# A change to a kernel

A Trainium2 kernel in raw Bass. Each change is traced through the code before it is run; then its result is given, and at the end why.

## The inputs

From the reference program:

~~~python
kernel_name = 'mk_vit_tower_d1_tok_img1024_r4_f1b3a9'
~~~

The reference program's inputs, by name, type and shape:

~~~text
x: float32 [32, 3, 96, 96]
L0_tok_W: float32 [256, 768]
L0_tok_b: float32 [256]
L0_tok_class_token: float32 [1, 1, 256]
L0_tok_pos_embedding: float32 [1, 37, 256]
L0_attn_ln1_w: float32 [256]
L0_attn_ln1_b: float32 [256]
L0_attn_q_w: float32 [256, 256]
L0_attn_q_b: float32 [256]
L0_attn_k_w: float32 [256, 256]
L0_attn_k_b: float32 [256]
L0_attn_v_w: float32 [256, 256]
L0_attn_v_b: float32 [256]
L0_attn_o_w: float32 [256, 256]
L0_attn_o_b: float32 [256]
L0_attn_ln2_w: float32 [256]
L0_attn_ln2_b: float32 [256]
L0_attn_fc_w: float32 [1024, 256]
L0_attn_fc_b: float32 [1024]
L0_attn_proj_w: float32 [256, 1024]
L0_attn_proj_b: float32 [256]
L0_ffn_gate_w: float32 [16, 256]
L0_ffn_Wg: float32 [16, 1024, 256]
L0_ffn_Wu: float32 [16, 1024, 256]
L0_ffn_Wd: float32 [16, 256, 1024]
L0_ffn_Sg: float32 [512, 256]
L0_ffn_Su: float32 [512, 256]
L0_ffn_Sd: float32 [256, 512]
~~~

## The kernel

This version passes the check below. Parts that the changes do not touch are left out, as marked.

~~~python
from contextlib import ExitStack
import numpy as np
import concourse.bass as bass
from concourse import mybir
P = 128
IMAGES, GRID, PATCH_K = 32, 36, 768
SEQ = GRID + 1
T = IMAGES * SEQ
TILES = -(-T // P)
TP = TILES * P
D = 256
KC = D // P
TKC = PATCH_K // P
H, HD = 16, 16
HH = H // 2
MLP = 1024
MC = MLP // P
E = 16
C = int(T * 2.0 / E)
HC = C // 2
SH = 512
SC = SH // P
ROW = D + E
BASE = SEQ + 2
BITS = 30
NOWHERE = 4096.0
PAIRS = MC // 2
WGU = 2 * KC * MLP
WEX = WGU + MC * D
EPS = 1e-5
COL_LN1W, COL_LN1B, COL_LN2W, COL_LN2B, COL_FCB = 0, 2, 4, 6, 8
COLS = 16
B_QKV, B_O, B_PROJ, BIASES = 0, 3 * D, 4 * D, 5 * D
PARTS = (0, 32, 64)
BP = PARTS[-1] + 1
K_ID, K_TRI = 0, P
K_CHUNK = 2 * P
K_PART = K_CHUNK + TILES * E
K_LIM = K_PART + TILES * E
K_IOTA = K_LIM + TILES * E
KCOLS = K_IOTA + HC
# ... lines 42 to 45 left out
ALU = mybir.AluOpType
ACT = mybir.ActivationFunctionType
AX = mybir.AxisListType.X
class Step:
    def __init__(self, i, c):
        self.i, self.c, self.par = i, c, c % 2
    @property
    def n(self):
        return self.i * 2 + self.c
    @property
    def half(self):
        return self.i + self.c // 2
    def off(self, k):
        return Step(self.i, self.c + k)
    def times(self, per, plus):
        return self.i * (2 * per) + (self.c * per + plus)
def vit_tower(nc, patches, sel, wtok, base, wqkv, bias, wo, wfc, wproj, cols, gate,
              wsh, wsd, wex, consts, out):
    with ExitStack() as ctx:
        def sb(name, shape, dt=F32):
            return ctx.enter_context(nc.sbuf_tensor(name, shape, dt))
        def sem(name):
            return ctx.enter_context(nc.semaphore(name))
        bank = [ctx.enter_context(nc.psum_tensor(f"bank{n}", [P, 512], F32)) for n in range(8)]
        ps_tok, ps_tr, ps_qk, ps_v, ps_o = bank[0], bank[1], bank[2], bank[3], bank[4]
        ps_fc, ps_proj = (bank[5], bank[6]), bank[7]
        ps_num = bank[0][:, D:D + HH * HD]
        ps_xn, ps_y = bank[3][:, D:2 * D], bank[7][:, D:2 * D]
        ps_logit, ps_count, ps_prefix, ps_slot = bank[0], bank[1], bank[0], bank[1][:, E:5 * E]
        ps_shared = (bank[2], bank[3], bank[5], bank[6])
        ps_sd = [bank[b][:, h * D:(h + 1) * D] for b in (4, 7, 5, 6) for h in range(2)]
        ps_gate, ps_up, ps_down = (bank[2], bank[5]), (bank[3], bank[6]), (bank[4], bank[7])
        ps_xt, ps_ot = bank[0], bank[1]
        rows = nc.dram_tensor("token_rows", (TP, ROW), F32).ap()
        kst = sb("kst", [P, KCOLS])
        ident = kst[:, K_ID:K_ID + P]
        colc = sb("colc", [P, COLS])
        nhalf = sb("nhalf", [P, 1])
        tri_b = sb("tri_b", [P, P], BF16)
        ones_b = sb("ones_b", [P, P], BF16)
        wtok_s = sb("wtok_s", [P, TKC, D])
        base_s = sb("base_s", [BASE, D])
        wqkv_s = sb("wqkv_s", [P, KC, 3 * D])
        bias_s = sb("bias_s", [BP, BIASES], BF16)
        wo_s = sb("wo_s", [P, KC, D])
        wfc_s = sb("wfc_s", [P, KC, MLP])
        wproj_s = sb("wproj_s", [P, MC, D])
        gate_s = sb("gate_s", [P, KC, E])
        wsh_s = sb("wsh_s", [P, KC, 2 * SH])
        wsd_s = sb("wsd_s", [P, SC, D])
        wex_s = [sb(f"wex_s{b}", [P, WEX]) for b in range(2)]
        patch_s = [sb(f"patch_s{b}", [P, TKC, P]) for b in range(2)]
        sel_s = [sb(f"sel_s{b}", [BASE, P]) for b in range(2)]
        h_all = sb("h_all", [P, TILES, D])
        x_all = sb("x_all", [P, TILES, D])
        hx = sb("hx", [P, D])
        stats = sb("stats", [P, 3, 6])
        mv = sb("mv", [P, 3, 2])
        tmp = sb("tmp", [P, 6])
        rstd = sb("rstd", [P, 4])
        xh = [sb(f"xh{b}", [P, D]) for b in range(2)]
        x2 = [sb(f"x2{b}", [P, D]) for b in range(2)]
        y_s = [sb(f"y_s{b}", [P, D]) for b in range(2)]
        xnT = sb("xnT", [P, KC, P])
        x2T = sb("x2T", [P, KC, P])
        attnT = sb("attnT", [P, KC, P])
        hidT = sb("hidT", [P, MC, P])
        neg = sb("neg", [P, 2 * D])
        expo = sb("expo", [P, 2 * D])
        qk = [sb(f"qk{b}", [P, 2 * D]) for b in range(2)]
        vx = [sb(f"vx{b}", [P, HD, H]) for b in range(2)]
        scratch = sb("scratch", [P, SC * TP])
        prod = [scratch[:, g * HH * D:(g + 1) * HH * D] for g in range(2)]
        raw, rest = (scratch[0:BP, x * BIASES:(x + 1) * BIASES] for x in range(2))
        qkt = sb("qkt", [P, H, H])
        num = sb("num", [P, HH, HD])
        den = sb("den", [P, H])
        rden = sb("rden", [P, H])
        attn = sb("attn", [P, D])
        yT = sb("yT", [P, KC, TP])
        mx = sb("mx", [P, TILES])
        score = sb("score", [P, TILES, E])
        sums = sb("sums", [P, TILES])
        cand = sb("cand", [P, E], I32)
        flip = sb("flip", [P, E], I32)
        cmp = sb("cmp", [P, TILES, E], BF16)
        ge = sb("ge", [P, TILES, 2, E], BF16)
        gef = sb("gef", [P, 2, TILES, E])
        pos = sb("pos", [P, TILES, E])
        pos2 = sb("pos2", [P, TILES, E])
        cgt = sb("cgt", [P, E])
        onehot = [sb(f"onehot{b}", [P, TILES, 2, HC], BF16) for b in range(2)]
        digits = sb("digits", [P, TILES, E, 4], BF16)
        slotf = sb("slotf", [HC, E, 4])
        warm = sb("warm", [1, 1])
        slot = sb("slot", [HC, E, 2], U32)
        gel_sh = sb("gel_sh", [P, 512])
        hshT = scratch[:].rearrange("p (m t) -> p m t", m=SC)
        o_init = [sb(f"o_init{b}", [P, D]) for b in range(2)]
        slot_g = [sb(f"slot_g{b}_{k}", [HC, 1], U32) for b in range(2) for k in range(2)]
        slot_s = [sb(f"slot_s{b}_{k}", [HC, 1], U32) for b in range(2) for k in range(2)]
        weight = [sb(f"weight{b}_{k}", [HC, 1]) for b in range(2) for k in range(2)]
        xg = [sb(f"xg{b}_{k}", [HC, ROW]) for b in range(2) for k in range(2)]
        taken = 0
        def part(n):
            nonlocal taken
            taken += n
            assert taken <= SC * TP
            return scratch[:, taken - n:taken]
        xgT = [part(KC * C).rearrange("p (k c) -> p k c", k=KC) for _ in range(2)]
        gel = [part(2 * C) for _ in range(2)]
        hexT = part(MC * C).rearrange("p (m c) -> p m c", m=MC)
        eoT = part(KC * C).rearrange("p (k c) -> p k c", k=KC)
        eo = [part(D)[0:HC] for _ in range(4)]
        w_in = {n: sem(f"in_{n}") for n in ("bias", "consts", "tok", "qkv", "o", "fc", "proj", "moe")}
        patch_in = [sem(f"patch_in{b}") for b in range(2)]
        gu_in = [sem(f"gu_in{b}") for b in range(2)]
        dn_in = [sem(f"dn_in{b}") for b in range(2)]
        y_out = [sem(f"y_out{b}") for b in range(2)]
        score_out = sem("score_out")
        init_out = [sem(f"init_out{b}") for b in range(2)]
        ones_made, casts_made, bias_made = sem("ones_made"), sem("casts_made"), sem("bias_made")
        tok_done, h_copied = sem("tok_done"), sem("h_copied")
        a_stats, a_rstd, x0_made, xh_made = sem("a_stats"), sem("a_rstd"), sem("x0_made"), sem("xh_made")
        xh_turned, xnT_made = sem("xh_turned"), sem("xnT_made")
        qk_done, v_done, neg_made, exp_made, v_made = sem("qk_done"), sem("v_done"), sem("neg_made"), sem("exp_made"), sem("v_made")
        qk_made, attn_made = sem("qk_made"), sem("attn_made")
        prod_made, num_done = sem("prod_made"), sem("num_done")
        attn_turned, attnT_made, o_done = sem("attn_turned"), sem("attnT_made"), sem("o_done")
        x1_made, c_stats, c_rstd, x2_made = sem("x1_made"), sem("c_stats"), sem("c_rstd"), sem("x2_made")
        x2_turned, x2T_made = sem("x2_turned"), sem("x2T_made")
        fc_done, hid_made = sem("fc_done"), sem("hid_made")
        proj_done, hx_made, h2_made = sem("proj_done"), sem("hx_made"), sem("h2_made")
        f_stats, f_rstd, y_made = sem("f_stats"), sem("f_rstd"), sem("y_made")
        y_turned, yT_made = sem("y_turned"), sem("yT_made")
        v_passed, p_passed = sem("v_passed"), sem("p_passed")
        v_chain, p_chain = sem("v_chain"), sem("p_chain")
        logits_done, centred, exps_made, scores_made = sem("logits_done"), sem("centred"), sem("exps_made"), sem("scores_made")
        cmp_made, counted = sem("cmp_made"), sem("counted")
        split_made, prefixed = sem("split_made"), sem("prefixed")
        digits_made, hot_made, slots_done, slots_made = sem("digits_made"), sem("hot_made"), sem("slots_done"), sem("slots_made")
        sgu_done, sgel_made, shid_made = sem("sgu_done"), sem("sgel_made"), sem("shid_made")
        sd_done, init_made = sem("sd_done"), sem("init_made")
        slot_copied = sem("slot_copied")
        row_in = [sem(f"row_in{b}") for b in range(2)]
        x_turned, xgT_made = sem("x_turned"), sem("xgT_made")
        egu_done, egel_made, ehid_made = sem("egu_done"), sem("egel_made"), sem("ehid_made")
        down_done, eoT_made, e_turned, eo_made = sem("down_done"), sem("eoT_made"), sem("e_turned"), sem("eo_made")
        scattered, weight_made = sem("scattered"), sem("weight_made")
        block = ctx.enter_context(nc.Block())
        SPAN = 2 * P
        SHARED = [(lo, m) for lo in range(0, TP, SPAN) for m in range(SC)]
        EARLY = 3
        FILL = [4 * (len(SHARED) - EARLY) * r // BITS for r in range(BITS + 1)]
        HIDE = {r: [j for j in range(EARLY, len(SHARED))
                    if min(q for q in range(BITS) if FILL[q + 1] >= 4 * (j - EARLY + 1)) + 2 == r]
                for r in range(BITS + 2)}
        @block.sync
        def _(sp):
            def load_patch(s):
                sp.dma_start(patch_s[s.par][:], patches[s.n]).then_inc(patch_in[s.par], 16)
                sp.dma_start(sel_s[s.par][:], sel[s.n]).then_inc(patch_in[s.par], 16)
            load_patch(Step(0, 0))
            sp.dma_start(wtok_s[:], wtok).then_inc(w_in["tok"], 16)
            sp.dma_start(base_s[:], base).then_inc(w_in["tok"], 16)
            load_patch(Step(0, 1))
            sp.dma_start(wo_s[:], wo).then_inc(w_in["o"], 16)
            sp.dma_start(wfc_s[:], wfc).then_inc(w_in["fc"], 16)
            sp.dma_start(wproj_s[:], wproj).then_inc(w_in["proj"], 16)
            def load_gu(s, e):
                sp.dma_start(wex_s[s.par][:, 0:WGU], wex[e, :, 0:WGU]).then_inc(gu_in[s.par], 16)
            def load_dn(s, e):
                sp.dma_start(wex_s[s.par][:, WGU:WEX], wex[e, :, WGU:WEX]).then_inc(dn_in[s.par], 16)
            def store_y(s):
                sp.wait_ge(y_made, s.times(1, 1))
                sp.dma_start(rows[bass.ds(s.n * P, P), 0:D], y_s[s.par][:]).then_inc(y_out[s.par], 16)
            def next_patch(s):
                sp.wait_ge(tok_done, s.times(1, -1))
                load_patch(s)
# ... lines 225 to 253 left out
        def _(gp):
            gp.memset(bias_s[:], 0.0)
            gp.memset(nhalf[:], -0.5)
            gp.memset(ones_b[:], 1.0)
            gp.memset(warm[:], 0.0).then_inc(ones_made, 1)
            gp.wait_ge(ones_made, 1)
            def inverse_root(k, var, base_count):
                gp.sem_inc(p_passed, 1)
                gp.tensor_scalar(tmp[:, k:k + 1], var, EPS, None, ALU.add).then_inc(p_chain, 1)
                gp.wait_ge(p_chain, base_count(1))
                return gp.tensor_tensor(rstd[:, k:k + 1], tmp[:, k:k + 1], nhalf[:], ALU.pow)
            def norm_c(s, at):
                gp.wait_ge(c_stats, s.times(1, 1))
                inverse_root(1, mv[:, 1, 1:2], at).then_inc(c_rstd, 1)
            def norm_a(s, at):
                gp.wait_ge(a_stats, s.times(1, 1))
                gp.wait_ge(xh_made, s.times(1, 0))
                inverse_root(0, mv[:, 0, 1:2], at).then_inc(p_chain, 1)
                gp.wait_ge(p_chain, at(2))
                gp.tensor_tensor(tmp[:, 4:5], rstd[:, 0:1], rstd[:, 0:1], ALU.mult).then_inc(p_chain, 1)
                gp.wait_ge(p_chain, at(3))
                gp.tensor_tensor(tmp[:, 5:6], tmp[:, 4:5], mv[:, 0, 1:2], ALU.mult).then_inc(p_chain, 1)
                gp.wait_ge(p_chain, at(4))
                inverse_root(3, tmp[:, 5:6], lambda k: at(4 + k)).then_inc(a_rstd, 1)
            def norm_f(s, at):
                gp.wait_ge(f_stats, s.times(1, 1))
                inverse_root(2, mv[:, 2, 1:2], at).then_inc(f_rstd, 1)
            def sum_hx(s):
                gp.wait_ge(x1_made, s.times(1, 1))
                gp.wait_ge(h2_made, s.times(1, 0))
                gp.tensor_tensor(hx[:], h_all[:, s.n, :], x_all[:, s.n, :], ALU.add).then_inc(hx_made, 1)
            for t in range(3):
                norm_a(Step(0, t), lambda k, t=t: 5 * t + k)
            def turn(s):
                at = lambda k: s.times(7, 8 + k)
                norm_c(s.off(-1), at)
                sum_hx(s.off(-1))
                norm_a(s.off(2), lambda k: at(1 + k))
                norm_f(s.off(-1), lambda k: at(6 + k))
            with gp.Fori(0, 3) as i:
                turn(Step(i, 1))
                turn(Step(i, 2))
            turn(Step(0, 7))
            count = 8 + 7 * 8
            for c in (TILES - 2, TILES - 1, TILES):
                s = Step(0, c - 1)
                norm_c(s, lambda k: count + k)
                sum_hx(s)
                norm_f(s, lambda k: count + 1 + k)
                count += 2
            def gather(s, first):
                gp.wait_ge(slot_copied, s.times(2, 2))
                if not first:
                    gp.wait_ge(x_turned, s.times(1, -1))
                    gp.wait_ge(weight_made, s.times(2, -2))
                for k in range(2):
                    b = 2 * s.par + k
                    gp.sem_inc(p_passed, 1)
                    gp.indirect_dma_start(xg[b][:], None, rows, bass.IndirectOffsetOnAxis(slot_g[b][:], 0))\
                      .then_inc(row_in[s.par], 16)
            def scatter(s):
                gp.wait_ge(eo_made, s.times(2, 2))
                for k in range(2):
                    b = 2 * s.par + k
                    if k or not (isinstance(s.n, int) and s.n == 0):
                        gp.wait_ge(scattered, s.times(32, 16 * k))
                    gp.sem_inc(p_passed, 1)
                    gp.indirect_dma_start(out, bass.IndirectOffsetOnAxis(slot_s[b][:], 0), eo[b], None,
                                          compute_op=ALU.add).then_inc(scattered, 16)
            for b in range(2):
                gp.wait_ge(y_out[b], 16 * TILES // 2)
            gp.wait_ge(score_out, 16)
            gather(Step(0, 0), True)
            gather(Step(0, 1), True)
            for b in range(2):
                gp.wait_ge(init_out[b], 16 * TILES // 2)
            with gp.Fori(0, E // 2 - 1) as i:
                for u in (1, 2):
                    gather(Step(i, u + 1), False)
                    scatter(Step(i, u - 1))
            scatter(Step(0, E - 2))
            scatter(Step(0, E - 1))
            gp.wait_ge(scattered, 32 * E)
        @block.scalar
        def _(act):
            for q in PARTS:
                act.dma_start(raw[q:q + 1, :], bias).then_inc(w_in["bias"], 16)
            act.dma_start(kst[:], consts).then_inc(w_in["consts"], 16)
            act.dma_start(colc[:], cols).then_inc(w_in["consts"], 16)
            act.dma_start(wqkv_s[:], wqkv).then_inc(w_in["qkv"], 16)
            def copy_h(s):
                act.wait_ge(tok_done, s.times(1, 1))
                act.activation(h_all[:, s.n, :], ps_tok[:, 0:D], ACT.Copy).then_inc(h_copied, 1)
            def scale_xh(s):
                act.wait_ge(x0_made, s.times(1, 1))
                act.activation(xh[s.par][:], x_all[:, s.n, :], ACT.Copy, scale=rstd[:, 3:4]).then_inc(xh_made, 1)
            def affine(dst, src, w, b):
                for k in range(KC):
                    last = act.activation(dst[:, k, :], src[:, k * P:(k + 1) * P], ACT.Identity,
                                          scale=colc[:, w + k:w + k + 1], bias=colc[:, b + k:b + k + 1])
                return last
            def turn_xn(s):
                act.wait_ge(xh_turned, s.times(1, 1))
                affine(xnT, ps_xn, COL_LN1W, COL_LN1B).then_inc(xnT_made, 1)
            def parts_qk(s):
                act.wait_ge(qk_done, s.times(1, 1))
                act.wait_ge(qk_made, s.times(1, 0))
                act.activation(neg[:], ps_qk[:], ACT.Relu, scale=-1.0).then_inc(neg_made, 1)
                act.wait_ge(neg_made, s.times(1, 1))
                act.activation(expo[:], neg[:], ACT.Exp, scale=-1.0).then_inc(exp_made, 1)
            def copy_v(s):
                act.wait_ge(v_done, s.times(1, 1))
                act.activation(vx[s.par][:].rearrange("p e h -> p (e h)"), ps_v[:, 0:D], ACT.Copy).then_inc(v_made, 1)
            def turn_attn(s):
                act.wait_ge(attn_turned, s.times(1, 1))
                act.activation(attnT[:].rearrange("p k t -> p (k t)"), ps_tr[:, 0:D], ACT.Copy).then_inc(attnT_made, 1)
            def turn_x2(s):
                act.wait_ge(x2_turned, s.times(1, 1))
                affine(x2T, ps_tr, COL_LN2W, COL_LN2B).then_inc(x2T_made, 1)
            def gelu(s):
                for g in range(2):
                    act.wait_ge(fc_done, s.times(2, g + 1))
                    for k in range(4):
                        m = 4 * g + k
                        last = act.activation(hidT[:, m, :], ps_fc[g][:, k * P:(k + 1) * P], ACT.Gelu,
                                              bias=colc[:, COL_FCB + m:COL_FCB + m + 1])
                    last.then_inc(hid_made, 1)
            def turn_y(s):
                act.wait_ge(y_turned, s.times(1, 1))
                act.activation(yT[:, :, bass.ds(s.n * P, P)], ps_y.rearrange("p (k t) -> p k t", k=KC),
                               ACT.Copy).then_inc(yT_made, 1)
            act.wait_ge(w_in["consts"], 32)
            copy_h(Step(0, 0))
            scale_xh(Step(0, 0))
            copy_h(Step(0, 1))
            turn_xn(Step(0, 0))
            parts_qk(Step(0, 0))
            copy_v(Step(0, 0))
            scale_xh(Step(0, 1))
            def turn(s, prev, nxt, third):
                if nxt:
                    turn_xn(s.off(1))
                if prev:
                    turn_attn(s.off(-1))
                if nxt:
                    parts_qk(s.off(1))
                    copy_v(s.off(1))
                if prev:
                    turn_x2(s.off(-1))
                if third:
                    copy_h(s.off(2))
                if prev:
                    gelu(s.off(-1))
                if third:
                    scale_xh(s.off(2))
                if prev:
                    turn_y(s.off(-1))
            def gelu_shared(j):
                act.wait_ge(sgu_done, j + 1)
                if j >= 2:
                    act.wait_ge(shid_made, j - 1)
                act.activation(gel_sh[:, (j % 2) * SPAN:(j % 2 + 1) * SPAN], ps_shared[j % 4][:, 0:SPAN],
                               ACT.Gelu).then_inc(sgel_made, 1)
            turn(Step(0, 0), False, True, True)
            with act.Fori(0, 3) as i:
                turn(Step(i, 1), True, True, True)
                turn(Step(i, 2), True, True, True)
            turn(Step(0, 7), True, True, True)
            turn(Step(0, 8), True, True, False)
            turn(Step(0, 9), True, False, False)
            s9 = Step(0, TILES - 1)
            turn_attn(s9)
            gelu_shared(0)
            gelu_shared(1)
            turn_x2(s9)
            gelu(s9)
            gelu_shared(2)
            act.activation(warm[:], warm[:], ACT.Exp)
            turn_y(s9)
            act.wait_ge(centred, 1)
            act.activation(score[:], score[:], ACT.Exp).then_inc(exps_made, 1)
            for j in range(EARLY, len(SHARED)):
                gelu_shared(j)
            def turn_x(s):
                act.wait_ge(x_turned, s.times(1, 1))
                act.activation(xgT[s.par].rearrange("p k c -> p (k c)"), ps_xt[:, 0:KC * C],
                               ACT.Copy).then_inc(xgT_made, 1)
            def gelu_e(s, p):
                act.wait_ge(egu_done, s.times(PAIRS, p + 1))
                act.activation(gel[p % 2], ps_gate[p % 2][:, 0:2 * C], ACT.Gelu).then_inc(egel_made, 1)
            def copy_eoT(s):
                act.wait_ge(down_done, s.times(1, 1))
                for k in range(KC):
                    last = act.activation(eoT[:, k, :], ps_down[k][:, 0:C], ACT.Copy)
                last.then_inc(eoT_made, 1)
            def expert(s, first, last):
                gelu_e(s, 0)
                if not first:
                    copy_eoT(s.off(-1))
                gelu_e(s, 1)
                gelu_e(s, 2)
                if not last:
                    turn_x(s.off(1))
                gelu_e(s, 3)
            turn_x(Step(0, 0))
            expert(Step(0, 0), True, False)
            with act.Fori(0, E // 2 - 1) as i:
                expert(Step(i, 1), False, False)
                expert(Step(i, 2), False, False)
            expert(Step(0, E - 1), False, True)
            copy_eoT(Step(0, E - 1))
        @block.vector
        def _(ve):
            ve.wait_ge(w_in["bias"], 16 * len(PARTS))
            ve.wait_ge(ones_made, 1)
            step = 0
            for n, q in enumerate(PARTS):
                for k in range(n + 1):
                    src = raw if k == 0 else rest
                    ve.tensor_copy(bias_s[q:q + 1, :], src[q:q + 1, :]).then_inc(bias_made, 1)
                    step += 1
                    if k < n:
                        ve.wait_ge(bias_made, step)
                        ve.tensor_tensor(rest[q:q + 1, :], src[q:q + 1, :], bias_s[q:q + 1, :], ALU.subtract).then_inc(bias_made, 1)
                        step += 1
                        ve.wait_ge(bias_made, step)
            ve.wait_ge(w_in["consts"], 32)
            ve.tensor_copy(tri_b[:], kst[:, K_TRI:K_TRI + P]).then_inc(casts_made, 1)
            def moments(k, src, at, done):
                ve.sem_inc(v_passed, 1)
                ve.bn_stats(stats[:, k, :], src).then_inc(v_chain, 1)
                ve.wait_ge(v_chain, at(1))
                ve.sem_inc(v_passed, 1)
                ve.bn_aggr(mv[:, k, :], stats[:, k, :]).then_inc(done, 1)
            def heads(ap, g):
                return ap.rearrange("p (h d) -> p h d", d=HD)[:, g * HH:(g + 1) * HH]
            def qk_product(s, g):
                q = heads(qk[s.par][:, 0:D], g).unsqueeze(2).to_broadcast([P, HH, H, HD])
                k = qk[s.par][:, D:2 * D].rearrange("p (j d) -> p j d", d=HD).unsqueeze(1).to_broadcast([P, HH, H, HD])
                ve.tensor_tensor(prod[g].rearrange("p (h j d) -> p h j d", h=HH, j=H), q, k, ALU.mult).then_inc(v_chain, 1)
            def qk_sum(s, g, at):
                ve.wait_ge(v_chain, at)
                ve.tensor_reduce(qkt[:, g * HH:(g + 1) * HH, :], prod[g].rearrange("p (h j d) -> p h j d", h=HH, j=H),
                                 AX, ALU.add).then_inc(v_chain, 1)
            def v_product_pe(s, at):
                ve.wait_ge(v_made, s.times(1, 1))
                ve.wait_ge(v_chain, at)
                a = qkt[:, HH:, :].rearrange("p h j -> p j h").unsqueeze(3).to_broadcast([P, H, HH, HD])
                v = vx[s.par][:].rearrange("p e j -> p j e").unsqueeze(2).to_broadcast([P, H, HH, HD])
                ve.tensor_tensor(prod[1].rearrange("p (j h e) -> p j h e", j=H, h=HH), a, v, ALU.mult).then_inc(prod_made, 1)
            def v_product(s, at):
                ve.wait_ge(v_chain, at)
                a = qkt[:, 0:HH, :].unsqueeze(2).to_broadcast([P, HH, HD, H])
                v = vx[s.par][:].unsqueeze(1).to_broadcast([P, HH, HD, H])
                ve.tensor_tensor(prod[0].rearrange("p (h e j) -> p h e j", h=HH, e=HD), a, v, ALU.mult).then_inc(v_chain, 1)
            def v_sum(s, at):
                ve.wait_ge(v_chain, at)
                ve.tensor_reduce(num[:], prod[0].rearrange("p (h e j) -> p h e j", h=HH, e=HD), AX, ALU.add).then_inc(v_chain, 1)
            def divide(s, g, src):
                return ve.tensor_tensor(heads(attn[:], g), src, rden[:, g * HH:(g + 1) * HH].unsqueeze(2).to_broadcast([P, HH, HD]),
                                        ALU.mult)
            def a_moments(s, at):
                ve.wait_ge(h_copied, s.times(1, 1))
                moments(0, h_all[:, s.n, :], at, a_stats)
            def a_scale(s):
                ve.wait_ge(a_rstd, s.times(1, 1))
                ve.wait_ge(a_stats, s.times(1, 1))
                ve.tensor_scalar(x_all[:, s.n, :], h_all[:, s.n, :], mv[:, 0, 0:1], rstd[:, 0:1],
                                 ALU.subtract, ALU.mult).then_inc(x0_made, 1)
            def c_moments(s, at):
                ve.wait_ge(o_done, s.times(1, 1))
                ve.tensor_tensor(x_all[:, s.n, :], ps_o[:, 0:D], x_all[:, s.n, :], ALU.add).then_inc(x1_made, 1)
                ve.wait_ge(x1_made, s.times(1, 1))
                moments(1, x_all[:, s.n, :], at, c_stats)
            def c_scale(s):
                ve.wait_ge(c_rstd, s.times(1, 1))
                ve.wait_ge(c_stats, s.times(1, 1))
                ve.tensor_scalar(x2[s.par][:], x_all[:, s.n, :], mv[:, 1, 0:1], rstd[:, 1:2],
                                 ALU.subtract, ALU.mult).then_inc(x2_made, 1)
            def f_moments(s, at):
                ve.wait_ge(proj_done, s.times(1, 1))
                ve.wait_ge(hx_made, s.times(1, 1))
                ve.tensor_tensor(h_all[:, s.n, :], ps_proj[:, 0:D], hx[:], ALU.add).then_inc(h2_made, 1)
                ve.wait_ge(h2_made, s.times(1, 1))
                moments(2, h_all[:, s.n, :], at, f_stats)
            def f_scale(s, has_older):
                ve.wait_ge(f_rstd, s.times(1, 1))
                ve.wait_ge(f_stats, s.times(1, 1))
                if has_older:
                    ve.wait_ge(y_out[s.par], s.half * 16)
                ve.tensor_scalar(y_s[s.par][:], h_all[:, s.n, :], mv[:, 2, 0:1], rstd[:, 2:3],
                                 ALU.subtract, ALU.mult).then_inc(y_made, 1)
            def combine(s):
                ve.wait_ge(exp_made, s.times(1, 1))
                ve.scalar_tensor_tensor(qk[s.par][:], ps_qk[:], 0.0, expo[:], ALU.max, ALU.add).then_inc(qk_made, 1)
# ... lines 549 to 553 left out
            CHAIN = 11
            def turn(s, at, prev, nxt, third):
                n = 0
                def gain():
                    nonlocal n
                    n += 1
                    return at(n)
                ve.wait_ge(qk_made, s.times(1, 1))
                qk_product(s, 1)
                product1 = gain()
                qk_product(s, 0)
                product0 = gain()
                if prev:
                    c_moments(s.off(-1), lambda k, n=n: at(n + k))
                    gain()
                qk_sum(s, 1, product1)
                sum1 = gain()
                if prev:
                    c_scale(s.off(-1))
                qk_sum(s, 0, product0)
                sum0 = gain()
                v_product_pe(s, sum1)
                if third:
                    a_moments(s.off(2), lambda k, n=n: at(n + k))
                    gain()
                ve.wait_ge(v_chain, sum0)
                ve.tensor_reduce(den[:], qkt[:], AX, ALU.add).then_inc(v_chain, 1)
                summed = gain()
                if nxt:
                    combine(s.off(1))
                if third:
                    a_scale(s.off(2))
                v_product(s, sum0)
                product0 = gain()
                ve.wait_ge(v_chain, summed)
                ve.reciprocal(rden[:], den[:]).then_inc(v_chain, 1)
                gain()
                v_sum(s, product0)
                done = gain()
                if prev:
                    f_moments(s.off(-1), lambda k, n=n: at(n + k))
                    gain()
                ve.wait_ge(v_chain, done)
                divide(s, 0, num[:])
                if prev:
                    f_scale(s.off(-1), not isinstance(s.n, int) or s.n >= 3)
                ve.wait_ge(num_done, s.times(1, 1))
                divide(s, 1, ps_num.rearrange("p (h e) -> p h e", e=HD)).then_inc(attn_made, 1)
                return n
            chain = 2
            chain += turn(Step(0, 0), lambda k: 2 + k, False, True, True)
            assert chain == CHAIN
            at = lambda s: lambda k: s.times(CHAIN, k)
            for c in (1, 2):
                turn(Step(0, c), at(Step(0, c)), True, True, True)
            with ve.Fori(0, 2) as i:
                for c in (3, 4):
                    turn(Step(i, c), at(Step(i, c)), True, True, True)
            turn(Step(0, 7), at(Step(0, 7)), True, True, True)
            chain = CHAIN * 8
            chain += turn(Step(0, 8), lambda k: CHAIN * 8 + k, True, True, False)
            chain += turn(Step(0, 9), lambda k, c=chain: c + k, True, False, False)
            def shared_hidden(j):
                lo, m = SHARED[j]
                ve.wait_ge(sgel_made, j + 1)
                ve.tensor_tensor(hshT[:, m, lo:lo + SPAN], ps_shared[j % 4][:, SPAN:2 * SPAN],
                                 gel_sh[:, (j % 2) * SPAN:(j % 2 + 1) * SPAN], ALU.mult).then_inc(shid_made, 1)
# ... lines 621 to 629 left out
            def link(ins):
                nonlocal chain
                chain += 1
                ins.then_inc(v_chain, 1)
                ve.wait_ge(v_chain, chain)
# ... lines 635 to 646 left out
            def shared_out(t):
                ve.wait_ge(sd_done, (t | 1) + 1)
                if t >= 2:
                    ve.wait_ge(init_out[t % 2], 16 * (t // 2))
                ve.tensor_tensor(o_init[t % 2][:], ps_sd[t % 8], h_all[:, t, :], ALU.add).then_inc(init_made, 1)
# ... lines 652 to 688 left out
            def hot(q):
                if q >= 2:
                    ve.wait_ge(slots_done, q - 1)
                a = pos[:, :, 2 * q:2 * q + 2].unsqueeze(3).to_broadcast([P, TILES, 2, HC])
                ve.tensor_tensor(onehot[q % 2][:], a, iota, ALU.is_equal).then_inc(hot_made, 1)
            def tokens(q):
                ve.wait_ge(slots_done, q + 1)
                f = slotf[:, 2 * q:2 * q + 2, :]
                ve.tensor_copy(f.rearrange("p e k -> p (e k)"), ps_slot[0:HC, 8 * q:8 * q + 8]).then_inc(slots_made, 1)
                ve.wait_ge(slots_made, q + 1)
                link(ve.scalar_tensor_tensor(slot[:, 2 * q:2 * q + 2, :], f[:, :, 0:2], float(P), f[:, :, 2:4], ALU.mult, ALU.add))
            def copy_slot(s):
                for k in range(2):
                    ve.tensor_copy(slot_g[2 * s.par + k][:], slot[:, s.n, k:k + 1]).then_inc(slot_copied, 1)
# ... lines 703 to 712 left out
            def hidden(s, p):
                ve.wait_ge(egel_made, s.times(PAIRS, p + 1))
                ve.tensor_tensor(hexT[:, 2 * p:2 * p + 2, :].rearrange("p m c -> p (m c)"),
                                 ps_up[p % 2][:, 0:2 * C], gel[p % 2], ALU.mult).then_inc(ehid_made, 1)
            def take_weight(s):
                if not (isinstance(s.n, int) and s.n < 2):
                    ve.wait_ge(eo_made, s.times(2, -2))
                ve.wait_ge(row_in[s.par], s.half * 32 + 32)
                for k in range(2):
                    ve.tensor_copy(weight[2 * s.par + k][:], xg[2 * s.par + k][:, bass.ds(s.n + D, 1)]).then_inc(weight_made, 1)
            def weigh(s):
                if not (isinstance(s.n, int) and s.n < 2):
                    ve.wait_ge(scattered, s.times(32, -32))
                for k in range(2):
                    ve.tensor_copy(slot_s[2 * s.par + k][:], slot[:, s.n, k:k + 1])
                ve.wait_ge(e_turned, s.times(1, 1))
                ve.wait_ge(weight_made, s.times(2, 2))
                for k in range(2):
                    ve.tensor_scalar(eo[2 * s.par + k], ps_ot[0:HC, k * D:(k + 1) * D],
                                     weight[2 * s.par + k][:], None, ALU.mult).then_inc(eo_made, 1)
# ... lines 733 to 765 left out
        def _(pe):
            def turn_two(dst, src, done):
                for k in range(KC):
                    last = pe.transpose(dst[:, k * P:(k + 1) * P], src[:, k * P:(k + 1) * P], ident)
                last.then_inc(done, 1)
            def add_bias(dst, lo, n):
                pe.matmul(dst[:, 0:n], ones_b[0:BP, :], bias_s[:, lo:lo + n], start=True, stop=False)
            def embed(s, part=None):
                cut = TKC // 2
                if part != 1:
                    pe.wait_ge(patch_in[s.par], s.half * 32 + 32)
                    if not (isinstance(s.n, int) and s.n == 0):
                        pe.wait_ge(h_copied, s.times(1, 0))
                    pe.matmul(ps_tok[:, 0:D], sel_s[s.par][:], base_s[:], start=True, stop=False)
                for k in range(cut if part == 1 else 0, cut if part == 0 else TKC):
                    last = pe.matmul(ps_tok[:, 0:D], patch_s[s.par][:, k, :], wtok_s[:, k, :], start=False, stop=(k == TKC - 1))
                if part != 0:
                    last.then_inc(tok_done, 1)
            def turn_xh(s):
                pe.wait_ge(xh_made, s.times(1, 1))
                if not (isinstance(s.n, int) and s.n == 0):
                    pe.wait_ge(v_made, s.times(1, 0))
                turn_two(ps_xn, xh[s.par], xh_turned)
            def project_qk(s):
                pe.wait_ge(xnT_made, s.times(1, 1))
                if not (isinstance(s.n, int) and s.n == 0):
                    pe.wait_ge(qk_made, s.times(1, 0))
                add_bias(ps_qk, B_QKV, 2 * D)
                for k in range(KC):
                    last = pe.matmul(ps_qk[:], xnT[:, k, :], wqkv_s[:, k, 0:2 * D], start=False, stop=(k == KC - 1))
                last.then_inc(qk_done, 1)
            def project_v(s):
                add_bias(ps_v, B_QKV + 2 * D, D)
                for k in range(KC):
                    last = pe.matmul(ps_v[:, 0:D], xnT[:, k, :], wqkv_s[:, k, 2 * D:3 * D], start=False, stop=(k == KC - 1))
                last.then_inc(v_done, 1)
            def turn_attn(s):
                pe.wait_ge(attn_made, s.times(1, 1))
                turn_two(ps_tr, attn, attn_turned)
            def project_attn(s):
                pe.wait_ge(attnT_made, s.times(1, 1))
                if not (isinstance(s.n, int) and s.n == 0):
                    pe.wait_ge(x1_made, s.times(1, 0))
                add_bias(ps_o, B_O, D)
                for k in range(KC):
                    last = pe.matmul(ps_o[:, 0:D], attnT[:, k, :], wo_s[:, k, :], start=False, stop=(k == KC - 1))
                last.then_inc(o_done, 1)
            def turn_x2(s):
                pe.wait_ge(x2_made, s.times(1, 1))
                turn_two(ps_tr, x2[s.par], x2_turned)
            def mlp(s):
                pe.wait_ge(x2T_made, s.times(1, 1))
                for m in range(MC):
                    for k in range(KC):
                        last = pe.matmul(ps_fc[m // 4][:, (m % 4) * P:(m % 4 + 1) * P], wfc_s[:, k, m * P:(m + 1) * P],
                                         x2T[:, k, :], start=(k == 0), stop=(k == KC - 1))
                    if m % 4 == 3:
                        last.then_inc(fc_done, 1)
            def project_mlp(s):
                if not (isinstance(s.n, int) and s.n == 0):
                    pe.wait_ge(h2_made, s.times(1, 0))
                    pe.wait_ge(yT_made, s.times(1, 0))
                add_bias(ps_proj, B_PROJ, D)
                for m in range(MC):
                    if m % 4 == 0:
                        pe.wait_ge(hid_made, s.times(2, m // 4 + 1))
                    last = pe.matmul(ps_proj[:, 0:D], hidT[:, m, :], wproj_s[:, m, :], start=False, stop=(m == MC - 1))
                last.then_inc(proj_done, 1)
            def turn_y(s):
                pe.wait_ge(y_made, s.times(1, 1))
                turn_two(ps_y, y_s[s.par], y_turned)
            def sum_values(s):
                pe.wait_ge(prod_made, s.times(1, 1))
                pe.wait_ge(h_copied, TILES if isinstance(s.n, int) and s.n > TILES - 3 else s.times(1, 3))
                n = HH * HD
                for j in range(H):
                    last = pe.matmul(ps_num, ident, prod[1][:, j * n:(j + 1) * n], start=(j == 0), stop=(j == H - 1))
                last.then_inc(num_done, 1)
            pe.wait_ge(w_in["tok"], 32)
            embed(Step(0, 0))
            embed(Step(0, 1))
            pe.wait_ge(w_in["consts"], 32)
            turn_xh(Step(0, 0))
            pe.wait_ge(bias_made, 9)
            pe.wait_ge(w_in["qkv"], 16)
            project_qk(Step(0, 0))
            project_v(Step(0, 0))
            def turn(s, prev, nxt, third):
                if nxt:
                    turn_xh(s.off(1))
                if prev:
                    turn_attn(s.off(-1))
                if nxt:
                    project_qk(s.off(1))
                if prev:
                    project_attn(s.off(-1))
                if nxt:
                    project_v(s.off(1))
                if third:
                    embed(s.off(2), 0)
                if prev:
                    turn_x2(s.off(-1))
                if third:
                    embed(s.off(2), 1)
                if prev:
                    mlp(s.off(-1))
                    project_mlp(s.off(-1))
                sum_values(s)
                if prev:
                    turn_y(s.off(-1))
            turn(Step(0, 0), False, True, True)
            pe.wait_ge(w_in["o"], 16)
            pe.wait_ge(w_in["fc"], 16)
            pe.wait_ge(w_in["proj"], 16)
            with pe.Fori(0, 3) as i:
                turn(Step(i, 1), True, True, True)
                turn(Step(i, 2), True, True, True)
            turn(Step(0, 7), True, True, True)
            turn(Step(0, 8), True, True, False)
            turn(Step(0, 9), True, False, False)
            def shared_gate_up(j):
                lo, m = SHARED[j]
                if j >= 4:
                    pe.wait_ge(shid_made, j - 3)
                for x in range(2):
                    for k in range(KC):
                        last = pe.matmul(ps_shared[j % 4][:, x * SPAN:(x + 1) * SPAN],
                                         wsh_s[:, k, x * SH + m * P:x * SH + (m + 1) * P], yT[:, k, lo:lo + SPAN],
                                         start=(k == 0), stop=(k == KC - 1))
                        if x == 1 and k == KC - 1:
                            last.then_inc(sgu_done, 1)
                        yield
            def logits(t):
                for k in range(KC):
                    last = pe.matmul(ps_logit[:, t * E:(t + 1) * E], yT[:, k, t * P:(t + 1) * P], gate_s[:, k, :],
                                     start=(k == 0), stop=(k == KC - 1))
                return last
            s9 = Step(0, TILES - 1)
            turn_attn(s9)
            project_attn(s9)
            pe.wait_ge(w_in["moe"], 48)
            for j in range(2):
                for _ in shared_gate_up(j):
                    pass
            turn_x2(s9)
            mlp(s9)
            project_mlp(s9)
            for _ in shared_gate_up(2):
                pass
            for t in range(TILES - 1):
                logits(t)
            turn_y(s9)
            pe.wait_ge(yT_made, TILES)
            logits(TILES - 1).then_inc(logits_done, 1)
            def shared_down(t):
                if t >= 8:
                    pe.wait_ge(init_made, 2)
                for m in range(SC):
                    last = pe.matmul(ps_sd[t % 8], hshT[:, m, t * P:(t + 1) * P], wsd_s[:, m, :],
                                     start=(m == 0), stop=(m == SC - 1))
                last.then_inc(sd_done, 1)
            filler = (step for j in range(EARLY, len(SHARED)) for step in shared_gate_up(j))
            for r in range(BITS):
                pe.wait_ge(cmp_made, r + 1)
                for t in range(TILES):
                    last = pe.matmul(ps_count[:, 0:E], ones_b[:], cmp[:, t, :], start=(t == 0), stop=(t == TILES - 1))
                last.then_inc(counted, 1)
                for _ in range(FILL[r + 1] - FILL[r]):
                    next(filler)
            pe.wait_ge(split_made, 2)
            pe.wait_ge(casts_made, 1)
            n = 2 * E
            g = ge[:].rearrange("p t k e -> p (t k e)")
            pe.matmul(ps_prefix[:, 0:TILES * n], tri_b[:], g, start=True, stop=False)
            for t in range(TILES - 1):
                left = TILES - 1 - t
                pe.matmul(ps_prefix[:, (t + 1) * n:TILES * n].rearrange("p (t c) -> p t c", c=n), ones_b[:],
                          g[:, t * n:(t + 1) * n].unsqueeze(1).to_broadcast([P, left, n]),
                          start=False, stop=(t == TILES - 2))
            for t in range(TILES):
                last = pe.matmul(ps_count[:, 0:E], ones_b[:], ge[:, t, 0, :], start=(t == 0), stop=(t == TILES - 1))
            last.then_inc(prefixed, 1)
            def slots(q):
                pe.wait_ge(hot_made, q + 1)
                if q:
                    pe.wait_ge(slots_made, q)
                for e in (2 * q, 2 * q + 1):
                    for t in range(TILES):
                        last = pe.matmul(ps_slot[0:HC, 4 * e:4 * e + 4], onehot[q % 2][:, t, e % 2, :], digits[:, t, e, :],
                                         start=(t == 0), stop=(t == TILES - 1))
                last.then_inc(slots_done, 1)
            pe.wait_ge(shid_made, len(SHARED))
            for t in range(4):
                shared_down(t)
            pe.wait_ge(digits_made, 1)
            slots(0)
            shared_down(4)
            slots(1)
            for t in range(5, TILES):
                shared_down(t)
            def turn_x(s):
                pe.wait_ge(row_in[s.par], s.half * 32 + 32)
                for b in range(2):
                    for k in range(KC):
                        last = pe.transpose(ps_xt[:, k * C + b * HC:k * C + (b + 1) * HC],
                                            xg[2 * s.par + b][:, k * P:(k + 1) * P], ident[0:HC, 0:HC])
                last.then_inc(x_turned, 1)
            def gate_up(s, p):
                if p == 0:
                    pe.wait_ge(gu_in[s.par], s.half * 16 + 16)
                    pe.wait_ge(xgT_made, s.times(1, 1))
                if not (isinstance(s.n, int) and s.n == 0 and p < 2):
                    pe.wait_ge(ehid_made, s.times(PAIRS, p - 1))
                for w, dst in ((0, ps_gate), (KC * MLP, ps_up)):
                    for x in range(2):
                        m = 2 * p + x
# ... lines 982 to 986 left out
            def down(s, p):
                if p == 0:
                    pe.wait_ge(dn_in[s.par], s.half * 16 + 16)
                pe.wait_ge(ehid_made, s.times(PAIRS, p + 1))
                for m in (2 * p, 2 * p + 1):
                    for k in range(KC):
                        lo = WGU + m * D + k * P
                        last = pe.matmul(ps_down[k][:, 0:C], wex_s[s.par][:, lo:lo + P], hexT[:, m, :],
                                         start=(m == 0), stop=(m == MC - 1))
                if p == PAIRS - 1:
                    last.then_inc(down_done, 1)
            def turn_eo(s):
                pe.wait_ge(eoT_made, s.times(1, 1))
                if not (isinstance(s.n, int) and s.n == 0):
                    pe.wait_ge(eo_made, s.times(2, 0))
                pe.wait_ge(slots_made, E // 2)
                for b in range(2):
                    for k in range(KC):
                        last = pe.transpose(ps_ot[0:HC, b * D + k * P:b * D + (k + 1) * P], eoT[:, k, b * HC:(b + 1) * HC], ident)
                last.then_inc(e_turned, 1)
# ... lines 1007 to 1037 left out
    def chunks(w):
        return np.ascontiguousarray(w.T.reshape(-1, P, w.shape[0]).transpose(1, 0, 2))
# ... lines 1040 to 1064 left out
    def expert_chunks(w):
        e, o, k = w.shape
        return w.transpose(0, 2, 1).reshape(e, k // P, P, o).transpose(0, 2, 1, 3).reshape(e, P, -1)
# ... lines 1068 to 1078 left out
_ORDER = ["patches", "sel", "wtok", "base", "wqkv", "bias", "wo", "wfc", "wproj", "cols", "gate",
          "wsh", "wsd", "wex", "consts"]
def kernel(**inputs):
    import concourse.bacc as _bacc
    from concourse.bass_utils import run_bass_kernel_spmd as _run
    laid = _lay_out(inputs)
    nc = _bacc.Bacc("TRN2", target_bir_lowering=False, num_devices=1)
    args = [nc.dram_tensor(f"in_{n}", laid[n].shape, mybir.dt.from_np(laid[n].dtype), kind="ExternalInput").ap()
            for n in _ORDER]
    args.append(nc.dram_tensor("out_rows", (TP, D), F32, kind="ExternalOutput").ap())
    vit_tower(nc, *args)
    r = _run(nc, [{f"in_{n}": laid[n] for n in _ORDER}], core_ids=[0])
    return r.results[0]["out_rows"][:T].reshape(IMAGES, SEQ, D)
~~~

## The check

Each version is built for the chip and then run in the instruction-level simulator with its race detector on. The run must end, and the outputs must be finite and agree with the reference within bounds. A version can fail by a data race, a semaphore race, a deadlock, NaN or inf, wrong values, a read of memory that it has not written, or a refusal by the build. The simulator fills memory that was never written with NaN and refuses most reads of bytes that still belong to an earlier tile.

## Change 1, to the kernel above

~~~diff
--- before.py
+++ after.py
@@ -355,10 +355,11 @@
             def turn_xn(s):
                 act.wait_ge(xh_turned, s.times(1, 1))
                 affine(xnT, ps_xn, COL_LN1W, COL_LN1B).then_inc(xnT_made, 1)
-            def parts_qk(s):
+            def negate_qk(s):
                 act.wait_ge(qk_done, s.times(1, 1))
                 act.wait_ge(qk_made, s.times(1, 0))
                 act.activation(neg[:], ps_qk[:], ACT.Relu, scale=-1.0).then_inc(neg_made, 1)
+            def exp_qk(s):
                 act.wait_ge(neg_made, s.times(1, 1))
                 act.activation(expo[:], neg[:], ACT.Exp, scale=-1.0).then_inc(exp_made, 1)
             def copy_v(s):
@@ -387,16 +388,23 @@
             scale_xh(Step(0, 0))
             copy_h(Step(0, 1))
             turn_xn(Step(0, 0))
-            parts_qk(Step(0, 0))
+            negate_qk(Step(0, 0))
+            exp_qk(Step(0, 0))
             copy_v(Step(0, 0))
             scale_xh(Step(0, 1))
-            def turn(s, prev, nxt, third):
+            turn_xn(Step(0, 1))
+            def load_exp():
+                act.activation(warm[:], warm[:], ACT.Exp)
+            def turn(s, older, prev, nxt, third):
                 if nxt:
-                    turn_xn(s.off(1))
+                    load_exp()
+                    negate_qk(s.off(1))
                 if prev:
                     turn_attn(s.off(-1))
+                if older:
+                    turn_y(s.off(-2))
                 if nxt:
-                    parts_qk(s.off(1))
+                    exp_qk(s.off(1))
                     copy_v(s.off(1))
                 if prev:
                     turn_x2(s.off(-1))
@@ -406,29 +414,29 @@
                     gelu(s.off(-1))
                 if third:
                     scale_xh(s.off(2))
-                if prev:
-                    turn_y(s.off(-1))
+                    turn_xn(s.off(2))
             def gelu_shared(j):
                 act.wait_ge(sgu_done, j + 1)
                 if j >= 2:
                     act.wait_ge(shid_made, j - 1)
                 act.activation(gel_sh[:, (j % 2) * SPAN:(j % 2 + 1) * SPAN], ps_shared[j % 4][:, 0:SPAN],
                                ACT.Gelu).then_inc(sgel_made, 1)
-            turn(Step(0, 0), False, True, True)
+            turn(Step(0, 0), False, False, True, True)
+            turn(Step(0, 1), False, True, True, True)
             with act.Fori(0, 3) as i:
-                turn(Step(i, 1), True, True, True)
-                turn(Step(i, 2), True, True, True)
-            turn(Step(0, 7), True, True, True)
-            turn(Step(0, 8), True, True, False)
-            turn(Step(0, 9), True, False, False)
+                turn(Step(i, 2), True, True, True, True)
+                turn(Step(i, 3), True, True, True, True)
+            turn(Step(0, 8), True, True, True, False)
+            turn(Step(0, 9), True, True, False, False)
             s9 = Step(0, TILES - 1)
             turn_attn(s9)
+            turn_y(Step(0, TILES - 2))
             gelu_shared(0)
             gelu_shared(1)
             turn_x2(s9)
             gelu(s9)
             gelu_shared(2)
-            act.activation(warm[:], warm[:], ACT.Exp)
+            load_exp()
             turn_y(s9)
             act.wait_ge(centred, 1)
             act.activation(score[:], score[:], ACT.Exp).then_inc(exps_made, 1)
@@ -850,17 +858,18 @@
             pe.wait_ge(w_in["qkv"], 16)
             project_qk(Step(0, 0))
             project_v(Step(0, 0))
-            def turn(s, prev, nxt, third):
-                if nxt:
-                    turn_xh(s.off(1))
-                if prev:
-                    turn_attn(s.off(-1))
+            turn_xh(Step(0, 1))
+            def turn(s, older, prev, nxt, third):
                 if nxt:
                     project_qk(s.off(1))
                 if prev:
-                    project_attn(s.off(-1))
+                    turn_attn(s.off(-1))
+                if older:
+                    turn_y(s.off(-2))
                 if nxt:
                     project_v(s.off(1))
+                if prev:
+                    project_attn(s.off(-1))
                 if third:
                     embed(s.off(2), 0)
                 if prev:
@@ -870,19 +879,19 @@
                 if prev:
                     mlp(s.off(-1))
                     project_mlp(s.off(-1))
+                if third:
+                    turn_xh(s.off(2))
                 sum_values(s)
-                if prev:
-                    turn_y(s.off(-1))
-            turn(Step(0, 0), False, True, True)
+            turn(Step(0, 0), False, False, True, True)
             pe.wait_ge(w_in["o"], 16)
             pe.wait_ge(w_in["fc"], 16)
             pe.wait_ge(w_in["proj"], 16)
+            turn(Step(0, 1), False, True, True, True)
             with pe.Fori(0, 3) as i:
-                turn(Step(i, 1), True, True, True)
-                turn(Step(i, 2), True, True, True)
-            turn(Step(0, 7), True, True, True)
-            turn(Step(0, 8), True, True, False)
-            turn(Step(0, 9), True, False, False)
+                turn(Step(i, 2), True, True, True, True)
+                turn(Step(i, 3), True, True, True, True)
+            turn(Step(0, 8), True, True, True, False)
+            turn(Step(0, 9), True, True, False, False)
             def shared_gate_up(j):
                 lo, m = SHARED[j]
                 if j >= 4:
@@ -902,6 +911,7 @@
                 return last
             s9 = Step(0, TILES - 1)
             turn_attn(s9)
+            turn_y(Step(0, TILES - 2))
             project_attn(s9)
             pe.wait_ge(w_in["moe"], 48)
             for j in range(2):
~~~

### Trace

1. Hunks in order.
   - ACT: `parts_qk` splits into `negate_qk` (reads bank 2, writes `neg`, increments `neg_made`) and `exp_qk` (reads `neg`, writes `expo`, increments `exp_made`).
   - ACT prelude: gains `turn_xn(Step(0, 1))`. A new `load_exp` runs `Exp` with `warm` as both input and output.
   - ACT `turn`: gains `older`. The order is load_exp, negate(s+1), turn_attn(s-1), turn_y(s-2), exp(s+1), copy_v(s+1), turn_x2, copy_h, gelu, scale_xh(s+2), turn_xn(s+2). `turn_y(s-1)` leaves the end.
   - ACT loop: turns 0 and 1 are peeled, `Fori(0, 3)` covers c=2,3, then 8 and 9. `turn_y(8)` runs after `turn_attn(s9)`, and the final warm activation becomes `load_exp()`.
   - PE prelude: gains `turn_xh(Step(0, 1))` (banks 3, `xh[1]`).
   - PE `turn`: project_qk(s+1), turn_attn(s-1), turn_y(s-2), project_v(s+1), project_attn(s-1), embed, turn_x2, mlp, project_mlp, turn_xh(s+2), sum_values(s).
   - PE loop: peeled the same way. `turn_y(8)` follows `turn_attn(s9)`.

2. Trip counts. TILES = ceil(1184/128) = 10. The loop covers Step(i,2) = 2,4,6 and Step(i,3) = 3,5,7. Third is true through 7, so the last `off(2)` is tile 9. `turn_xh` runs 0 and 1 in the prelude, then 2..9: ten. `turn_xn` likewise is ten. `turn_y` runs for s-2 = 0..7 in turns 2..9, then 8, then 9: ten on both engines. Parity: `Step(i,2).off(-2)` has c=0 and n=2i; `Step(i,3).off(-2)` has c=1. Both agree with `y_s[s.par]`.

3. Bank 3: can PE `turn_xh(s+2)` meet ACT's `copy_v(s+1)` read? It runs `pe.wait_ge(v_made, s.times(1, 0))`; for tile 2 that is v_made >= 2, so copy_v(0) and copy_v(1) are over. `project_v(s+1)` has no wait of its own. It follows `project_qk(s+1)`, whose `xnT_made` wait shows that turn_xn(s+1) has finished reading bank 3. The preceding turn_xh(s+1) already waited for copy_v(s). Closed.

4. `xnT` has one buffer. Does `turn_xn(s+2)` overwrite it while `project_v(s+1)` reads? It waits xh_turned >= s+3, posted by a transpose after project_v(s+1) in the PE queue. The Trainium skill's TensorE page says matmuls start and complete in program order. The prelude case: turn_xn(1) waits xh_turned >= 2, behind project_v(0). That closes.

5. Bank 7: `turn_y(s-2)` against `ps_proj`. In turn 4, `turn_y(2)` waits y_made >= 3. DVE makes y(2) after `f_moments(2)` has read ps_proj, guarded by `ve.wait_ge(h2_made, ...)`. Then project_mlp(3) waits h2_made >= 3 and yT_made >= 3, so ACT's read of ps_y for tile 2 is over. f_moments(3) follows proj_done >= 4, hence later still. No collision.

6. `y_s` has two slots. May `f_scale(s-1)` overwrite what PE `turn_y(s-3)` reads? f_scale(s-1) comes after proj_done >= s; project_mlp(s-1) stands behind turn_y(s-2) and turn_y(s-3). Ordered, and the DMA side keeps its `y_out` wait.

7. Bank 2, `neg`, `expo`: `negate_qk(s+1)` waits qk_done >= s+2 and qk_made >= s+1. combine(s) waited for exp_made, so exp(s) had finished reading `neg`. `exp_qk` keeps the `neg_made` wait. combine(s+1) reads bank 2 only after exp_made, with negate before it. The first trip: negate(1) waits qk_made >= 1, from the DVE prelude (left out). No race here.

8. `vx`, `attn`, `xh`. copy_v(s+1) remains after ACT's turn_attn(s-1), whose attn_turned goes back to attn_made and to both products of s-1. divide(s,0) stands behind f_moments(s-1) and its proj_done, hence behind PE turn_attn(s-1). scale_xh(s+2) follows ACT's turn_xn(s+1) of the previous turn, which waited xh_turned >= s+2, past the read of xh by turn_xh(s). All three are held.

9. Deadlock question: `sum_values(s)` now stands behind `turn_xh(s+2)`. For s=4 the transpose needs xh_made >= 7, from ACT scale_xh(6) after gelu(3). That needs x0_made(6), from DVE `a_scale(6)`, which precedes `f_moments` and the `num_done` wait in DVE turn 4. Its a_rstd comes from GpSimd norm_a(6), behind norm_c(3) and sum_hx(3), neither needing num_done(4). ACT turn_y(2) needs PE turn_y(2), before project_v(5), and y(2) was made in DVE turn 3. project_mlp(3) wants yT_made >= 3, given by that early ACT turn_y. No cycle. In the prelude, turn_xh(1) needs v_made >= 1 and ACT issues copy_v(0) before scale_xh(1).

10. Tail. project_mlp(9) waits yT_made >= 9, so yT tile 8 exists before logits(8). ACT's turn_y(8) precedes gelu_shared(0). PE's shared products j=0,1 write banks 2 and 3: attn_made >= 10 shows that combine(9) and copy_v(9) are done. Sound.

11. New operand: `act.activation(warm[:], warm[:], ACT.Exp)`. Who writes `warm` first? `gp.memset(warm[:], 0.0).then_inc(ones_made, 1)`. ACT has no ones_made wait, but it passed x0_made >= 1 in scale_xh(0), which rests on a_rstd from GpSimd after its own ones_made wait. Between two load_exp calls, the negate that follows posts neg_made and exp_qk waits for it; the Trainium skill calls ScalarE a strict FIFO. The initialising write is ordered.

12. What values does `warm` take? The operand is in place, with no reset anywhere in the printed code. In the version before, the Exp ran once: exp(0) = 1. Now `load_exp()` runs under `if nxt`, in turns 0..8, then once in the tail: ten times.
    - turn 0: exp(0) = 1
    - turn 1: exp(1) = 2.718
    - turn 2: exp(2.718) = 15.15
    - turn 3: exp(15.15) = about 3.8e6
    - turn 4: exp(3.8e6) exceeds the fp32 maximum of 3.4e38, so +inf.
    Turns 5..8 and the tail keep exp(+inf) = +inf; the skill's ScalarE page gives +Inf→+Inf for exp. Thus an ACT instruction in the second trip of the Fori loop (Step(1,2) = 4) writes an infinity to SBUF.

13. Does that reach the output? `warm` is read only by its own activation in the printed lines, so the rows written to `out` stay finite. The fault is an infinity on the way, seen by a simulator that tests instruction results for finiteness.

14. Weighing. The reordering holds: banks 3 and 7, `xnT`, `y_s` and the semaphore counts all close, and no cycle was found. The one certain event on every schedule is the fifth in-place exponential, which overflows in turn 4. The forecast is that the run stops there for a non-finite value; it would pass only if intermediate infinities in an otherwise unused cell go unchecked.

Verdict before the run: it produces NaN or inf (chance of passing: 22 in 100).

### Result

The version produced NaN or inf.

~~~text
NonfiniteError: dt.float32@warm_set:[[1, 1], [1, 1]]_acted has 1 nonfinite elements, 100%
~~~

## Trying a fix

Step 12 found this fault. The message's `warm_set` is the tile `warm` with ACT's write, and its 1 nonfinite element, 100%, is the single [1, 1] cell overflowing in turn 4. A repair can bound every feedback value; one argument in `load_exp` mends all ten calls.

~~~diff
--- before.py
+++ after.py
@@ -395,5 +395,5 @@
             turn_xn(Step(0, 1))
             def load_exp():
-                act.activation(warm[:], warm[:], ACT.Exp)
+                act.activation(warm[:], warm[:], ACT.Exp, scale=-1.0)
             def turn(s, older, prev, nxt, third):
                 if nxt:
~~~

With `scale=-1.0` the cell goes 0, 1, about 0.368, 0.692, and stays between 0 and 1 for any number of calls. The scale form already runs in `exp_qk`, and no tile, count or semaphore changes. The Exp before `negate_qk` remains. The risk is a race or wait in the reordered turns beyond turn 4, which the stop hid; the bank and buffer orders recounted in steps 3 to 10 make that less likely. Chance of passing: 83 in 100.

The patched version passed the check.

The run confirms that with `scale=-1.0` no activation result is non-finite and that the reordered turns after turn 4 pass as well; the patched version was not run on a chip. The patch cures the fault: each call now returns a value between 0 and 1, whatever the number of calls. It gives up no order and no part of the change. The cell still feeds on itself, now harmlessly.

## Why change 1 failed

The rule that decides the case is that an in-place operation whose cell is not reset carries its result into its next call, so the start value, the function and the number of calls together decide how far the value goes. It comes from the operands in the code and the finiteness check that the message shows. Before the change the line stood once, outside any loop. On a chip the printed code lets no other instruction read `warm`, and the ScalarE page maps +Inf to +Inf for exp, so likely only the checker objects (not run).

The trace in hindsight. The forecast was right, and by the true cause. Step 12 decided it: the in-place operand, the missing reset and the count of calls hold when recounted. The result settles the doubt left in steps 13 and 14: the simulator does check an activation's result for finiteness, even in a cell that no other printed line reads. The patched version changes only the scale of `load_exp()` and passes, so the reordering judged sound in steps 3 to 10 passed the simulator; for the chip that remains not run. Step 7 leaned on a left-out DVE prelude for the first `qk_made`.

To carry over. When an instruction, such as a dummy activation used to load a table, is moved from a single call into a loop, check whether its output is also its input and is not reset, and iterate the function by hand over all its calls. A simulator that checks each activation's result for finiteness fails on an overflow even where nothing else reads the cell.
